# Re-plan of PSUM banks, waits and load order in the set-up phase of a raw two-layer graph network kernel (fused weights, combined weights, bias row)

A Trainium2 kernel in raw Bass, reviewed for correctness before it was run.

## The reference

~~~python
import numpy as np
import jax
import jax.numpy as jnp
def _softmax(x, axis=-1):
    return jax.nn.softmax(x, axis=axis)
def _gelu(x):
    return jax.nn.gelu(x, approximate=True)
def _silu(x):
    return jax.nn.silu(x)
def _sigmoid(x):
    return jax.nn.sigmoid(x)
def _layernorm(x, axis=-1, eps=1e-05):
    m = jnp.mean(x, axis=axis, keepdims=True)
    v = jnp.var(x, axis=axis, keepdims=True)
    return (x - m) / jnp.sqrt(v + eps)
def _scatter_add(tgt, idx, src, axis=0):
    return tgt.at[idx].add(src)
def _segment_sum(src, seg, n):
    return jax.ops.segment_sum(src, seg, n)
kernel_name = 'mk_adj_preln_d2_adj_r2_8ea906'
def setup_inputs(seed: int=0):
    np.random.seed(seed)
    _w = jnp.asarray
    def _rec_inputs():
        import jax
        import jax.numpy as jnp
        _gk = jax.random.key(seed)
        x = -0.0002928 + 1 * jax.random.normal(jax.random.fold_in(_gk, 1), (2048, 256), jnp.float32)
        _w = (1.0 + jnp.arange(2048, dtype=jnp.float32)) ** (-0.5)
        _w = _w / _w.mean()
        _pij = jnp.clip(0.00195312 * _w[:, None] * _w[None, :], 0.0, 1.0)
        _a = jax.random.uniform(jax.random.fold_in(_gk, 2), (2048, 2048)) < _pij
        adj = _a.astype(jnp.int32)
        return (x, adj)
    x, adj = _rec_inputs()
    def _L0_gnn_setup():
        import jax, jax.numpy as jnp
        import numpy as np
        N, D_IN, D_OUT = (4096, 256, 256)
        key = jax.random.key(seed)
        ks = jax.random.split(key, 8)
        scale_in = 1.0 / np.sqrt(D_IN)
        scale_cat = 1.0 / np.sqrt(2 * D_OUT)
        return {'x': jax.random.normal(ks[0], (N, D_IN), dtype=jnp.float32), 'adj': jax.random.randint(ks[1], (N, N), 0, 2, dtype=jnp.int32), 'W_self': jax.random.uniform(ks[2], (D_IN, D_OUT), jnp.float32, -scale_in, scale_in), 'b_self': jax.random.uniform(ks[3], (D_OUT,), jnp.float32, -scale_in, scale_in), 'W_nb': jax.random.uniform(ks[4], (D_IN, D_OUT), jnp.float32, -scale_in, scale_in), 'b_nb': jax.random.uniform(ks[5], (D_OUT,), jnp.float32, -scale_in, scale_in), 'W_comb': jax.random.uniform(ks[6], (2 * D_OUT, D_OUT), jnp.float32, -scale_cat, scale_cat), 'b_comb': jax.random.uniform(ks[7], (D_OUT,), jnp.float32, -scale_cat, scale_cat)}
    _L0_gnn_all = _L0_gnn_setup()
    _L0_gnn_in = {k: v for k, v in _L0_gnn_all.items() if k in ('W_self', 'b_self', 'W_nb', 'b_nb', 'W_comb', 'b_comb')}
    del _L0_gnn_all
    def _L1_gnn_setup():
        import jax, jax.numpy as jnp
        import numpy as np
        N = 2048
        STATE_DIM = 256
        OUTPUT_DIM = 256
        N_STEPS = 5
        W_STD = 0.02
        def _lin_params(key, out_dim, in_dim):
            W = jax.random.normal(key, (out_dim, in_dim), dtype=jnp.float32) * W_STD
            b = jnp.zeros((out_dim,), dtype=jnp.float32)
            return (W, b)
        key = jax.random.key(seed)
        ks = jax.random.split(key, 10)
        prop_state = jax.random.normal(ks[0], (N, STATE_DIM), dtype=jnp.float32)
        A = jax.random.randint(ks[1], (N, N), 0, 2, dtype=jnp.int64)
        in_W, in_b = _lin_params(ks[2], STATE_DIM, STATE_DIM)
        out_W, out_b = _lin_params(ks[3], STATE_DIM, STATE_DIM)
        r_W, r_b = _lin_params(ks[4], STATE_DIM, 3 * STATE_DIM)
        z_W, z_b = _lin_params(ks[5], STATE_DIM, 3 * STATE_DIM)
        h_W, h_b = _lin_params(ks[6], STATE_DIM, 3 * STATE_DIM)
        o1_W, o1_b = _lin_params(ks[7], STATE_DIM, STATE_DIM)
        o2_W, o2_b = _lin_params(ks[8], OUTPUT_DIM, STATE_DIM)
        return {'prop_state': prop_state, 'A': A, 'in_W': in_W, 'in_b': in_b, 'out_W': out_W, 'out_b': out_b, 'r_W': r_W, 'r_b': r_b, 'z_W': z_W, 'z_b': z_b, 'h_W': h_W, 'h_b': h_b, 'o1_W': o1_W, 'o1_b': o1_b, 'o2_W': o2_W, 'o2_b': o2_b}
    _L1_gnn_all = _L1_gnn_setup()
    _L1_gnn_in = {k: v for k, v in _L1_gnn_all.items() if k in ('in_W', 'in_b', 'out_W', 'out_b', 'r_W', 'r_b', 'z_W', 'z_b', 'h_W', 'h_b', 'o1_W', 'o1_b', 'o2_W', 'o2_b')}
    del _L1_gnn_all
    return {'x': x, 'adj': adj, 'L0_gnn_W_self': _L0_gnn_in['W_self'], 'L0_gnn_b_self': _L0_gnn_in['b_self'], 'L0_gnn_W_nb': _L0_gnn_in['W_nb'], 'L0_gnn_b_nb': _L0_gnn_in['b_nb'], 'L0_gnn_W_comb': _L0_gnn_in['W_comb'], 'L0_gnn_b_comb': _L0_gnn_in['b_comb'], 'L1_gnn_in_W': _L1_gnn_in['in_W'], 'L1_gnn_in_b': _L1_gnn_in['in_b'], 'L1_gnn_out_W': _L1_gnn_in['out_W'], 'L1_gnn_out_b': _L1_gnn_in['out_b'], 'L1_gnn_r_W': _L1_gnn_in['r_W'], 'L1_gnn_r_b': _L1_gnn_in['r_b'], 'L1_gnn_z_W': _L1_gnn_in['z_W'], 'L1_gnn_z_b': _L1_gnn_in['z_b'], 'L1_gnn_h_W': _L1_gnn_in['h_W'], 'L1_gnn_h_b': _L1_gnn_in['h_b'], 'L1_gnn_o1_W': _L1_gnn_in['o1_W'], 'L1_gnn_o1_b': _L1_gnn_in['o1_b'], 'L1_gnn_o2_W': _L1_gnn_in['o2_W'], 'L1_gnn_o2_b': _L1_gnn_in['o2_b']}
def reference(x, adj, L0_gnn_W_self, L0_gnn_b_self, L0_gnn_W_nb, L0_gnn_b_nb, L0_gnn_W_comb, L0_gnn_b_comb, L1_gnn_in_W, L1_gnn_in_b, L1_gnn_out_W, L1_gnn_out_b, L1_gnn_r_W, L1_gnn_r_b, L1_gnn_z_W, L1_gnn_z_b, L1_gnn_h_W, L1_gnn_h_b, L1_gnn_o1_W, L1_gnn_o1_b, L1_gnn_o2_W, L1_gnn_o2_b):
    import jax
    import jax.numpy as jnp
    def _L0_gnn_ref(x, adj, W_self, b_self, W_nb, b_nb, W_comb, b_comb):
        import jax, jax.numpy as jnp
        import numpy as np
        N, D_IN, D_OUT = (4096, 256, 256)
        mask = (adj > 0).astype(x.dtype)
        deg = jnp.sum(mask, axis=1, keepdims=True)
        agg = mask @ x / jnp.maximum(deg, 1.0)
        self_f = x @ W_self + b_self
        nb_f = agg @ W_nb + b_nb
        combined = jnp.concatenate([self_f, nb_f], axis=-1)
        out = combined @ W_comb + b_comb
        return jax.nn.relu(out)
    def _L1_gnn_ref(prop_state, A, in_W, in_b, out_W, out_b, r_W, r_b, z_W, z_b, h_W, h_b, o1_W, o1_b, o2_W, o2_b):
        import jax, jax.numpy as jnp
        import numpy as np
        N = 2048
        STATE_DIM = 256
        OUTPUT_DIM = 256
        N_STEPS = 5
        W_STD = 0.02
        def _lin_params(key, out_dim, in_dim):
            W = jax.random.normal(key, (out_dim, in_dim), dtype=jnp.float32) * W_STD
            b = jnp.zeros((out_dim,), dtype=jnp.float32)
            return (W, b)
        Af = A.astype(prop_state.dtype)
        AfT = Af.T
        state = prop_state
        for _ in range(N_STEPS):
            s_in = state @ in_W.T + in_b
            s_out = state @ out_W.T + out_b
            a_in = Af @ s_in
            a_out = AfT @ s_out
            a = jnp.concatenate([a_in, a_out, state], axis=-1)
            r = jax.nn.sigmoid(a @ r_W.T + r_b)
            z = jax.nn.sigmoid(a @ z_W.T + z_b)
            joined = jnp.concatenate([a_in, a_out, r * state], axis=-1)
            h_hat = jnp.tanh(joined @ h_W.T + h_b)
            state = (1.0 - z) * state + z * h_hat
        out = jnp.tanh(state @ o1_W.T + o1_b) @ o2_W.T + o2_b
        return out
    h = jnp.maximum(_layernorm(x, axis=-1), 0.0)
    x = x + _L0_gnn_ref(h, adj, L0_gnn_W_self, L0_gnn_b_self, L0_gnn_W_nb, L0_gnn_b_nb, L0_gnn_W_comb, L0_gnn_b_comb)
    h = jnp.maximum(_layernorm(x, axis=-1), 0.0)
    x = x + _L1_gnn_ref(h, adj, L1_gnn_in_W, L1_gnn_in_b, L1_gnn_out_W, L1_gnn_out_b, L1_gnn_r_W, L1_gnn_r_b, L1_gnn_z_W, L1_gnn_z_b, L1_gnn_h_W, L1_gnn_h_b, L1_gnn_o1_W, L1_gnn_o1_b, L1_gnn_o2_W, L1_gnn_o2_b)
    return x
_drawn_inputs = setup_inputs
def setup_inputs(seed=0):
    import zlib
    import numpy as np
    out = dict(_drawn_inputs(seed))
    spreads = {'L1_gnn_in_b': (0.0, 0.479),
     'L1_gnn_out_b': (0.0, 0.464),
     'L1_gnn_r_b': (0.0, 0.8),
     'L1_gnn_z_b': (0.0, 0.8),
     'L1_gnn_h_b': (0.0, 0.781),
     'L1_gnn_o1_b': (0.0, 0.1),
     'L1_gnn_o2_b': (0.0, 0.1)}
    factors = {'L0_gnn_b_self': 6.031,
     'L0_gnn_b_nb': 5.329,
     'L0_gnn_b_comb': 3.171,
     'L1_gnn_in_W': 4.72,
     'L1_gnn_out_W': 4.379,
     'L1_gnn_r_W': 8.0,
     'L1_gnn_z_W': 8.0}
    for name, (base, spread) in spreads.items():
        noise = np.random.default_rng([zlib.crc32(name.encode()), seed]).standard_normal(out[name].shape)
        drawn = base * np.exp(spread * noise) if base else spread * noise
        out[name] = jnp.asarray(drawn.astype(out[name].dtype))
    for name, factor in factors.items():
        out[name] = (out[name] * factor).astype(out[name].dtype)
    return out
~~~

## The kernel before

This version passed the check below.

Parts that the change does not touch are left out, as marked.

~~~python
import concourse.bass as bass
from concourse import mybir
from contextlib import ExitStack
FP32 = mybir.dt.float32
FP16 = mybir.dt.float16
BF16 = mybir.dt.bfloat16
INT32 = mybir.dt.int32
ALU = mybir.AluOpType
ACT = mybir.ActivationFunctionType
P = 128
N = 2048
D = 256
NT = N // P
FT = D // P
NB = 4
BN = N // NB
BT = BN // P
GATES = 3 * D
KG = 6
STEPS = 5
HALF = NT // 2
M1, M2, M3, M4, M5, M6, M7 = range(7)
PLAIN = (M1, M6, M5, M2, M7, M3, M4)
EARLY = (M1, M2, M6, M5, M7, M3, M4)
LATE = (M1, M5, M2, M6, M3, M7, M4)
GATE = (M1, M5, M6, M2, M7, M3, M4)
FIRST = -2
LOADS = (M1, M6, M5, M2, M7, M3, M4)
SLOTS = 6
PARTS, AT_U2, AT_U3 = 9, 3, 9
ORDER = (0, 2, 1, 3)
LEAVES = ("L11", "L22", "L12", "L21")
SCALE = 2.0 ** 11
EPS = 1e-5
RING = 3
LEAD = 3
C_ID, C_ONE, C_END = 0, P, 2 * P
STAGE_AT = [8, 13, 14]
H2_BANKS = [6, 6, 6, 4]
H2_AT = 12
HIGH_AT = [1, 4, 8]
LOW_AT = [2, 5, 9]
TURN_AT = [4, 7, 10, 12]
WARM = 10
def graph_net(nc, x, adj, w_in, w_out, wg_t, w0_t, w_comb, w_o, cols, b_comb, o2_b, consts, out):
    ctx = ExitStack()
    with ctx:
        def sb(name, shape, dt):
            return ctx.enter_context(nc.sbuf_tensor(name, shape, dt))
        def sem(name):
            return ctx.enter_context(nc.semaphore(name))
        fused_d = nc.dram_tensor("fused_d", [P, 4, GATES], FP32, kind="Internal").ap()
        x1_d = nc.dram_tensor("x1_d", [P, NT, D], FP32, kind="Internal").ap()
        quad_d = nc.dram_tensor("quad_d", [2, 2, 7, P, HALF, BN], FP16, kind="Internal").ap()
        KB = 1024
# ... lines 56 to 58 left out
        def at(name, offset, shape, dt):
            return nc.alloc_sbuf_tensor_at(name, shape, dt, offset=slab_at + offset)
        A = at("A", 0, [P, NB, NT, BN], FP16)
        AT = at("AT", 64 * KB, [P, NB, NT, BN], FP16)
        SN = at("SN", 128 * KB, [P, NT, 2, D], FP16)
        work = at("work", 144 * KB, [P, 16384], mybir.dt.uint8)
        WG = at("WG", 160 * KB, [P, KG, GATES], FP32)
        ST = at("ST", 178 * KB, [P, FT, N], FP32)
        H = at("H", 194 * KB, [P, FT, BN], FP32)
        DR = at("DR", 198 * KB, [P, N], FP16)
# ... lines 69 to 72 left out
        LF = at("LF", 32 * KB, [P, 7, HALF, 2, P], FP16)
# ... lines 74 to 83 left out
        XS = at("XS", 152 * KB, [P, 4, BN], FP32)
# ... lines 85 to 94 left out
        TT = at("TT", 0, [P, 2, 2, BN], FP32)
        wo = at("wo", 8 * KB, [P, 2, 2 * D], FP32)
        ob = at("ob", 12 * KB, [P, D], FP32)
        cst = sb("cst", [P, C_END], FP32)
        id16 = sb("id16", [P, P], FP16)
        col = sb("col", [P, 16], FP32)
# ... lines 101 to 111 left out
        idle16 = work[:, 0:2 * BN].bitcast(FP16)
        xs = SN[:, :, :, :].rearrange("p t s d -> p t (s d)").bitcast(FP32)
        wflat = WG[:, :, :].rearrange("p k n -> p (k n)")
        ring = wflat[:, 0:RING * 1024].bitcast(INT32).rearrange("p (s r w) -> p s r w", s=RING, r=2)
        W12 = wflat[:, 3072:4096].rearrange("p (k n) -> p k n", k=4)
        bias0 = wflat[:, 4096:4096 + D]
        u_tmp = wflat[:, 4096 + D:4096 + 2 * D]
        mask = DR[:, :].rearrange("p (r n) -> p r n", r=4)
# ... lines 120 to 122 left out
        Hf = H[:, :, :].rearrange("p k n -> p (k n)")
        one_col = cst[:, C_ONE:C_ONE + P]
        late = [A[:, c, 8:16, :].rearrange("p t n -> p (t n)").bitcast(FP32) for c in range(4)]
        wgR = [late[w][:, 0:2 * GATES].rearrange("p (k n) -> p k n", k=2) for w in range(2)]
        b_combR = late[0][:, 2 * GATES:2 * GATES + D]
        ioR = late[2][:, 0:4 * D].rearrange("p (w j f) -> p w j f", w=2, j=2)
        w0R = late[2][:, 4 * D:8 * D].rearrange("p (j n) -> p j n", j=2)
        wcR = late[3][:, 0:4 * D].rearrange("p (j n) -> p j n", j=4)
        L0 = late[3][:, 4 * D:4 * D + 4 * P].rearrange("p (k r) -> p k r", k=4)
        h32 = AT[:, 1, :, :].rearrange("p t n -> p (t n)").bitcast(FP32).rearrange("p (t d) -> p t d", t=NT)
        scaled = AT[:, 2, :, :].rearrange("p t n -> p (t n)").bitcast(FP32)[:, 0:4 * GATES].rearrange(
            "p (w j n) -> p w j n", w=2, j=2)
        fusedS = AT[:, 3, :, :].rearrange("p t n -> p (t n)").bitcast(FP32)[:, 0:4 * GATES].rearrange(
            "p (k n) -> p k n", k=4)
        bank = [ctx.enter_context(nc.psum_tensor(f"bank{i}", [P, 512], FP32)) for i in range(8)]
        gate_bank = bank[4:8]
        ld_c, ld_w0, ld_o = sem("ld_c"), sem("ld_w0"), sem("ld_o")
        ld_w = [sem(f"ld_w_{w}") for w in ("in", "out")]
        ld_wj = [sem(f"ld_w_in_rows{j}") for j in range(2)]
        ld_x = [sem(f"ld_x{i}") for i in range(2)]
        ld_ring = [sem(f"ld_ring{i}") for i in range(RING)]
        st_fused, st_x1, st_out = sem("st_fused"), sem("st_x1"), sem("st_out")
        id16_ready = sem("id16_ready")
        left_ready = sem("left_ready")
        fused_ready = sem("fused_ready")
        fused_out = sem("fused_out")
        w12_out = sem("w12_out")
        setup_done = sem("setup_done")
        w12_sum, gsum = sem("w12_sum"), sem("gsum")
        bias_row, bias_out = sem("bias_row"), sem("bias_out")
        warm = sem("warm")
        var_ready, sqrt_ready = sem("var_ready"), sem("sqrt_ready")
        h_ready = sem("h_ready")
        h_hi, h_lo = sem("h_hi"), sem("h_lo")
        hT_ready, hT_act, hT_dve = sem("hT_ready"), sem("hT_act"), sem("hT_dve")
        conv = sem("conv")
        tr_ready = sem("tr_ready")
        at_act, at_dve = sem("at_act"), sem("at_dve")
        mask_ready, mask_used = sem("mask_ready"), sem("mask_used")
        agg_act, agg_dve = sem("agg_act"), sem("agg_dve")
        rdeg_ready = sem("rdeg_ready")
        dense_ready, x1_ready = sem("dense_ready"), sem("x1_ready")
# ... lines 165 to 177 left out
        x_ready = sem("x_ready")
        part_ready, part_act, part_dve = sem("part_ready"), sem("part_act"), sem("part_dve")
        value_ready, squashed = sem("value_ready"), sem("squashed")
        rs2_ready, kept_ready = sem("rs2_ready"), sem("kept_ready")
        own_ready, reset_ready = sem("own_ready"), sem("reset_ready")
        late_sum = sem("late_sum")
        moved, node_ready = sem("moved"), sem("node_ready")
        leaf_ready, leaf_act, leaf_sum = sem("leaf_ready"), sem("leaf_act"), sem("leaf_sum")
        leaf_hi, leaf_lo = sem("leaf_hi"), sem("leaf_lo")
        o1_ready, o1_act, o2_ready, o2_dve = sem("o1_ready"), sem("o1_act"), sem("o2_ready"), sem("o2_dve")
        dve_chain = sem("dve_chain")
        block = ctx.enter_context(nc.Block())
        def quad(m, c, half):
            return m[:, c, :, :].rearrange("p (u h q) n -> p u h (q n)", u=2, h=2)[:, :, half, :]
        def half_banks(g):
            return bank[4 * (g % 2):4 * (g % 2) + 4]
        def x_of(n):
            return (X11, X12, X21, X22) if n >= 0 else first_X[n - FIRST]
        def xt_of(n):
            return (XT2, XT3, XT4) if n >= 0 else first_XT[n - FIRST]
        def xs_of(n):
            return XS if n >= 0 else first_XS
        def rt_of(n):
            return (RT2 if n >= 0 else first_RT2), RT3, RT4
        def bufs_of(n):
            return gate_buf if n >= 0 else first_gate
        def gate_place(n, j, op):
            return (LATE if n == FIRST + 1 and j == 0 else GATE).index(op)
        def place(n, x, op):
            return (EARLY if n % 2 == 0 and x == 0 else PLAIN).index(op)
        def act_place(n, x, what):
            return (("m1", "c11", "m5") if n % 2 == 0 and x == 0 else ("m1", "m5", "c11")).index(what)
        def leaf_tiles(p):
            return [(f, BT * (2 * p + h) + q) for f in range(2) for h in range(2) for q in range(BT)]
        @block.sync
        def _(sp):
            x_v = x.rearrange("(t p) d -> p t d", p=P)
            for j in range(2):
                sp.dma_start(wgR[0][:, j, :], wg_t[j * P:j * P + P, :]).then_inc(ld_wj[j], 16)
                sp.dma_start(ioR[:, 0, j, :], w_in[j * P:j * P + P, :]).then_inc(ld_wj[j], 16)
            sp.dma_start(ioR[:, 1], w_out.rearrange("(j p) f -> p j f", p=P)).then_inc(ld_w[1], 16)
            sp.dma_start(wgR[1], wg_t[D:2 * D, :].rearrange("(k p) n -> p k n", p=P)).then_inc(ld_w[1], 16)
            for h in range(2):
                sp.dma_start(xs[:, 8 * h:8 * h + 8, :], x_v[:, 8 * h:8 * h + 8, :]).then_inc(ld_x[h], 16)
            sp.dma_start(w0R, w0_t.rearrange("(j p) n -> p j n", p=P)).then_inc(ld_w0, 16)
            sp.dma_start(wcR, w_comb.rearrange("(j p) n -> p j n", p=P)).then_inc(ld_w0, 16)
            adj_v = adj.rearrange("(b h r p) (c w) -> b c h p r w", b=NB, h=2, r=2, p=P, c=4)
            for k in range(2 * 4 * NB):
                b, c, h = k // 8, k // 2 % 4, k % 2
                if k >= RING:
                    sp.wait_ge(conv, 2 * (k - RING + 1))
                sp.dma_start(ring[:, k % RING, :, :], adj_v[b, c, h]).then_inc(ld_ring[k % RING], 16)
            sp.wait_ge(conv, 4 * NT)
            sp.wait_ge(at_act, NT * NB // 2)
            sp.wait_ge(at_dve, NT * NB // 2)
            for p in range(2):
# ... lines 234 to 282 left out
        def _(pool):
            pool.wait_ge(ld_c, 48)
            for w in range(2):
                if w == 1:
                    pool.wait_ge(ld_w[1], 32)
                for j in range(2):
                    if w == 0:
                        pool.wait_ge(ld_wj[j], 32)
                    nc.gpsimd.tensor_scalar(scaled[:, w, j, :], wgR[w][:, j, :], col[:, 2 * w + j:2 * w + j + 1], None,
                                            ALU.mult).then_inc(gsum, 1)
                pool.wait_ge(gsum, 3 * w + 2)
                nc.gpsimd.tensor_tensor(scaled[:, w, 0, :], scaled[:, w, 0, :], scaled[:, w, 1, :],
                                        ALU.add).then_inc(gsum, 1)
            pool.wait_ge(fused_out, 8)
            pool.dma_start(fused_d, fusedS).then_inc(st_fused, 16)
            for b in range(NB):
                pool.wait_ge(x1_ready, BT * (b + 1))
                pool.dma_start(x1_d[:, BT * b:BT * b + BT, :], xs[:, BT * b:BT * b + BT, :]).then_inc(st_x1, 16)
        @block.tensor
        def _(pe):
            ident = cst[:, C_ID:C_ID + P]
            def mm(o, l, r, start, stop, again=False):
                return pe.matmul(o, l, r, start=start, stop=stop, skip_group_check=again)
            pe.wait_ge(warm, 2)
            for e in range(WARM):
                mm(bank[7][:, :], idle16[:, 0:P], idle16[:, :], True, True)
            def fuse(e, j):
                w, f = e // 2, e % 2
                for part, (lo, hi) in enumerate(((0, 512), (512, GATES))):
                    last = mm(bank[4 + 2 * (e % 2) + part][:, 0:hi - lo], ioR[:, w, j, f * P:f * P + P],
                              wgR[w][:, j, lo:hi], j == 0, j == 1)
                    if j == 1:
                        last.then_inc(fused_ready, 1)
            for j in range(2):
                pe.wait_ge(ld_wj[j], 32)
                fuse(0, j)
                fuse(1, j)
            pe.wait_ge(ld_w[1], 32)
            for e in range(2, 4):
                pe.wait_ge(fused_out, 2 * (e - 1))
                fuse(e, 0)
                fuse(e, 1)
            def turn_h(b):
                pe.wait_ge(h_ready, b + 1)
                if b == 0:
                    pe.wait_ge(bias_out, 1)
                else:
                    pe.wait_ge(hT_act, b)
                    pe.wait_ge(hT_dve, b)
                for f in range(FT):
                    for q in range(BT):
                        last = pe.transpose(bank[6 + f][:, q * P:q * P + P],
                                            h32[:, BT * b + q, f * P:f * P + P], ident)
                last.then_inc(hT_ready, 1)
            pe.wait_ge(ld_c, 48)
            pe.wait_ge(ld_w0, 32)
            for w in range(2):
                for i in range(2):
                    for j in range(2):
                        last = mm(bank[w][:, i * D:i * D + D], w0R[:, j, w * D + i * P:w * D + i * P + P],
                                  wcR[:, 2 * w + j, :], j == 0, j == 1)
            last.then_inc(w12_sum, 1)
            pe.wait_ge(left_ready, 1)
            pe.wait_ge(fused_out, 8)
            for j in range(4):
                mm(bank[7][:, 0:D], L0[:, j, :], wcR[:, j, :], j == 0, False)
            mm(bank[7][:, 0:D], cst[0:1, C_ONE:C_ONE + P], b_combR[0:1, :], False, True).then_inc(bias_row, 1)
            def bias_column(i):
                if i == 0:
                    pe.wait_ge(gsum, 6)
                w, t = i // 6, i % 6
                last = pe.matmul(bank[2][:, NT + i:NT + i + 1], scaled[:, w, 0, t * P:t * P + P],
                                 cst[:, C_ONE:C_ONE + 1], start=(i == 0), stop=True, skip_group_check=True)
                if i == 11:
                    last.then_inc(setup_done, 1)
            def turn_adj(i):
                b, m = i // NT, i % NT
                pe.wait_ge(conv, 4 * (4 * b + m // 4 + 1))
                if i == 0:
                    pe.wait_ge(id16_ready, 1)
                    pe.wait_ge(fused_out, 8)
                if i >= 3:
                    if i % 2 == 1:
                        pe.wait_ge(at_act, (i - 3) // 2 + 1)
                    else:
                        pe.wait_ge(at_dve, (i - 3) // 2 + 1)
                o = bank[3 + (i + 1) % 3][:, 0:256].bitcast(FP16)
                for q in range(BT):
                    last = pe.transpose(o[:, q * P:q * P + P], A[:, m // BT, BT * b + q, m % BT * P:m % BT * P + P], id16[:, :])
                last.then_inc(tr_ready, 1)
            def mean_sum(i):
                b, m = i // NT, i % NT
                pe.wait_ge(mask_ready, i + 1)
                if m % BT == 0 and b == 0:
                    pe.wait_ge(h_hi, m // BT + 1)
                    pe.wait_ge(h_lo, m // BT + 1)
                if m == 0 and b == 0:
                    pe.wait_ge(w12_out, 1)
                if m == 0 and b > 0:
                    pe.wait_ge(agg_act, b)
                    pe.wait_ge(agg_dve, b)
                    pe.wait_ge(rdeg_ready, b)
                mk = mask[:, i % 4, :]
                for s in range(2):
                    for f in range(FT):
                        mm(bank[f][:, :], hi_lo[:, m, s, f * P:f * P + P], mk, m == 0 and s == 0,
                           m == NT - 1 and s == 1)
                for q in range(BT):
                    last = pe.matmul(bank[2][:, BT * b + q:BT * b + q + 1], mk[:, q * P:q * P + P],
                                     one16[:, 0:1], start=False, stop=(m == NT - 1),
                                     skip_group_check=True)
                last.then_inc(mask_used, 1)
            def dense(b, half):
                if b == 0:
# ... lines 397 to 401 left out
                for q in (2 * half, 2 * half + 1):
# ... lines 403 to 405 left out
                    for f in range(FT):
                        mm(bank[6 + q % 2][:, 0:D], ST[:, f, n0:n0 + P], W12[:, f, :], f == 0, f == 1)
                pe.wait_ge(agg_act, b + 1)
                pe.wait_ge(agg_dve, b + 1)
                for q in (2 * half, 2 * half + 1):
                    o = bank[6 + q % 2]
                    for f in range(FT):
                        last = mm(o[:, D:2 * D], H[:, f, q * P:q * P + P], W12[:, 2 + f, :], f == 0, f == 1)
                    last.then_inc(dense_ready, 1)
            def turn_h2(b):
                pe.wait_ge(h2_ready, b + 1)
                pair = H2_BANKS[b]
                for f in range(FT):
                    for q in range(BT):
                        last = pe.transpose(bank[pair + f][:, q * P:q * P + P], h2[:, q, f * P:f * P + P], ident)
                last.then_inc(h2T_ready, 1)
            for i in range(LEAD):
                turn_adj(i)
# ... lines 424 to 439 left out
            def spread(b, m0, m1):
                def node_tile(m, first, end):
                    for s in range(2):
                        for f in range(FT):
                            l = SN[:, m, s, f * P:f * P + P]
                            start, stop = first and s == 0, end and s == 1
                            mm(half_banks(b)[f][:, :], l, AT[:, b, m, :], start, stop)
                            last = mm(half_banks(b)[2 + f][:, :], l, A[:, b, m, :], start, stop)
                    return last
                node_tile(m0, m0 == 0, False)
                if m0 + 1 < min(m1, NT - 1):
                    with pe.Fori(m0 + 1, min(m1, NT - 1)) as m:
                        node_tile(m, False, False)
                if m1 == NT:
                    last = node_tile(NT - 1, False, True)
                    return last
            def spread_degrees(w):
                for t in range(NT):
                    last = mm(gate_bank[t // BT][:, (t % BT) * P:(t % BT) * P + P], one16[:, :],
                              diag[:, w, t, :], True, True)
                    if t % BT == BT - 1:
                        last.then_inc(deg_ready, 1)
            def leaf(p, op, o):
                f, h = {"L11": (0, 0), "L12": (0, 1), "L22": (1, 1), "L21": (1, 0)}[op]
                for q in range(BT):
                    n0 = (2 * p + h) * BN + q * P
                    last = pe.transpose(o[:, q * P:q * P + P], ST[:, f, n0:n0 + P], ident)
                last.then_inc(leaf_ready, 1)
            def product(n, x, op, o, k0, k1):
                k = 14 * n + 7 * x + LOADS.index(op)
# ... lines 470 to 472 left out
                for t in range(k0, k1):
                    for h in range(2):
                        last = mm(o[:, :], LF[:, op, t, h, :], b[:, t, :],
                                  t == 0 and h == 0 and op in (M1, M5, M6),
                                  t == HALF - 1 and h == 1, True)
                if k1 == HALF:
                    last.then_inc(prod_ready, 1)
            def products(n, x):
                s, p = n // 2, n % 2
# ... lines 482 to 527 left out
            def gate_group(n, j, last_step):
# ... lines 529 to 541 left out
                else:
                    third = {M1: r_state[:, 0, :], M2: r_state[:, 3, :], M3: r_state[:, 2, :],
                             M4: rt4[:, :], M5: r_state[:, 1, :], M6: rt2[:, :], M7: rt3[:, :]}
                def part(op, o, alone=False):
                    for k in range(FT):
                        mm(o[:, :], W7[:, op, j, k, :], right[op][:, k, :],
                           k == 0 and (alone or op in (M1, M5, M6)), False, True)
                    mm(o[:, :], W7[:, op, j, 2, :], third[op], False, True, True).then_inc(part_ready, 1)
                def turn_fresh():
                    if j == 0 and p == 1 and not last_step:
# ... lines 552 to 660 left out
            def out1(b):
# ... lines 662 to 668 left out
                for o in range(2):
                    for f in range(FT):
                        last = mm(bank[2 * (b % 2) + o][:, :], wo[:, f, o * P:o * P + P],
                                  ST[:, f, b * BN:b * BN + BN], f == 0, f == 1)
                    last.then_inc(o1_ready, 1)
            def out2(b):
                pe.wait_ge(o1_act, 2 * (b + 1))
# ... lines 676 to 679 left out
                for q in range(BT):
                    for o in range(2):
                        last = mm(gate_bank[2 * (b % 2) + q // 2][:, (q % 2) * D:(q % 2) * D + D],
                                  TT[:, b % 2, o, q * P:q * P + P], wo[:, o, D:2 * D], o == 0, o == 1)
                    if q % 2 == 1:
                        last.then_inc(o2_ready, 1)
            out1(0)
            for b in range(NB):
# ... lines 688 to 691 left out
        def _(act):
            def copy(o, i, scale=1.0, **kw):
                return nc.scalar.activation(o, i, ACT.Copy, scale=scale, **kw)
            act.dma_start(cst[:, :], consts).then_inc(ld_c, 16)
            act.dma_start(col[:, :], cols).then_inc(ld_c, 16)
            act.dma_start(b_combR[0:1, :], b_comb).then_inc(ld_c, 16)
            def convert(k, r):
                b, c, h = k // 8, k // 2 % 4, k % 2
# ... lines 700 to 704 left out
                t = BT * b + 2 * h + r
                copy(A[:, c, t, :], ring[:, k % RING, r, :],
                     accum_out=degA[:, t, c:c + 1]).then_inc(conv, 1)
            def move_adj(i):
                b, m = i // NT, i % NT
                act.wait_ge(tr_ready, i + 1)
                if i == NT:
                    act.wait_ge(hT_ready, NB)
                    act.wait_ge(h_lo, 4)
                if i == 3 * NT:
                    act.wait_ge(st_fused, 16)
                copy(AT[:, b, m, :], bank[3 + (i + 1) % 3][:, 0:256].bitcast(FP16),
                     accum_out=degT[:, m, b:b + 1]).then_inc(at_act, 1)
            act.wait_ge(warm, 2)
            nc.scalar.activation(nrm[:, 2, 0:1], nrm[:, 3, 0:1], ACT.Sqrt)
            for e in range(4):
                for part, (lo, hi) in enumerate(((0, 512), (512, GATES))):
                    act.wait_ge(fused_ready, 2 * e + part + 1)
                    copy(fusedS[:, e, lo:hi], bank[4 + 2 * (e % 2) + part][:, 0:hi - lo],
                         1.0 / SCALE).then_inc(fused_out, 1)
            act.wait_ge(var_ready, 1)
            nc.scalar.activation(nrm[:, 1, :], nrm[:, 0, :], ACT.Sqrt).then_inc(sqrt_ready, 1)
            for k in range(2):
                for r in range(2):
                    convert(k, r)
            def high(q):
                act.wait_ge(h_ready, q + 1)
                nc.scalar.activation(hi_lo[:, BT * q:BT * q + BT, 0, :], h32[:, BT * q:BT * q + BT, :],
                                     ACT.Relu).then_inc(h_hi, 1)
            def move_h(q):
                act.wait_ge(hT_ready, q + 1)
                nc.scalar.activation(ST[:, 0, q * BN:q * BN + BN], bank[6][:, :], ACT.Relu,
                                     scale=1.0 / SCALE).then_inc(hT_act, 1)
            high(0)
            act.wait_ge(w12_sum, 1)
            for w in range(2):
                ins = copy(W12[:, 2 * w:2 * w + 2, :].rearrange("p k n -> p (k n)"), bank[w][:, :])
            ins.then_inc(w12_out, 1)
            act.wait_ge(bias_row, 1)
            copy(bias0, bank[7][:, 0:D]).then_inc(bias_out, 1)
            def block_end(b):
                def sums():
                    act.wait_ge(mask_used, NT * (b + 1))
                    if b > 0:
                        act.wait_ge(h2T_ready, b)
                        act.wait_ge(sn_lo, b)
                    copy(H[:, 0, :], bank[0][:, :], 1.0 / SCALE).then_inc(agg_act, 1)
                def root():
                    act.wait_ge(var_ready, b + 2)
                    nc.scalar.activation(nrm[:, 1, 0:BT], nrm[:, 0, 0:BT], ACT.Sqrt).then_inc(sqrt_ready, 1)
                def state():
                    act.wait_ge(h2_ready, b + 1)
                    act.wait_ge(st_x1, 16 * (b + 1))
                    copy(SN[:, BT * b:BT * b + BT, 0, :], h2, SCALE).then_inc(sn_hi, 1)
                def turned():
                    act.wait_ge(h2T_ready, b + 1)
                    copy(ST[:, 0, b * BN:b * BN + BN], bank[H2_BANKS[b]][:, :]).then_inc(s_act, 1)
                return sums, root, state, turned
            for i in range(NT * NB):
                k = 2 * (i // 4 + 1) + i % 4 // 2
                if i == 0:
                    move_adj(0)
                if k < 8 * NB:
                    convert(k, i % 2)
                if i % NT == 0 and i:
                    block_end(i // NT - 1)[0]()
                if i % 2 == 0 and i:
                    move_adj(i)
                if i in HIGH_AT:
                    high(HIGH_AT.index(i) + 1)
                if i - LEAD in TURN_AT:
                    move_h(TURN_AT.index(i - LEAD))
                if i >= NT and i % NT in STAGE_AT:
                    block_end(i // NT - 1)[1 + STAGE_AT.index(i % NT)]()
            sums, root, state, turned = block_end(NB - 1)
            for stage in (sums, root, state, turned):
                stage()
            def out_pq(b):
                act.wait_ge(agg_done, b + 1)
                for f in range(FT):
                    copy(first_X[b // 2][b % 2][:, f, :], half_banks(b)[f][:, :]).then_inc(pq_act, 1)
            def leaf_first(i, order, banks):
                p, k0 = i % 2, BT * (i % 2)
                for op in order:
# ... lines 789 to 791 left out
                    o = banks[op][:, :].rearrange("p (q n) -> p q n", q=BT)
                    copy(fresh[op][:, :, :], o).then_inc(leaf_act, 1)
                    copy(LF[:, (M1, M4, M2)[at_op], k0:k0 + BT, 0, :], o, SCALE).then_inc(leaf_hi, 1)
            def leaf_sums(i):
                k0 = BT * (i % 2)
                for count, op, m in ((2, "S2", M6), (1, "S1", M5), (3, "S3", M7), (4, "S4", M3)):
                    act.wait_ge(leaf_sum, 4 * i + count)
                    copy(LF[:, m, k0:k0 + BT, 0, :], fresh[op][:, :, :], SCALE).then_inc(leaf_hi, 1)
            def products(n, x):
                g = 5 * n + x
# ... lines 802 to 806 left out
                def take(what):
                    op, o, i = {"m1": (M1, m1, a), "m5": (M5, m5, c), "c11": (M2, x1f[:, 0, :], a)}[what]
                    act.wait_ge(prod_ready, base + place(n, x, op) + 1)
                    if what == "m5" and x == 1:
                        act.wait_ge(node_ready, 4 * (n - FIRST))
                    copy(o, i[:, :]).then_inc(prod_act, 1)
                if n % 2 == 0 and x == 0:
                    i = 2 * (n // 2) + 1
# ... lines 815 to 825 left out
            def gate_group(n, j, last_step):
# ... lines 827 to 832 left out
                act.wait_ge(part_ready, 7 * done + gate_place(n, j, M1) + 1)
                copy(m1_buf[:, g % 2, :], a[:, :]).then_inc(part_act, 1)
                act.wait_ge(part_ready, 7 * done + gate_place(n, j, M5) + 1)
                if n == FIRST and j == 1:
                    act.wait_ge(sums_out[4], 16 * 4)
                copy(buf[:, 2, :], c[:, :]).then_inc(part_act, 1)
                fresh_here = j == 0 and p == 1 and not last_step
                if fresh_here:
# ... lines 841 to 869 left out
        def _(dve):
            v = nc.vector
            chain = [0]
            def link(ins):
                chain[0] += 1
                ins.then_inc(dve_chain, 1)
                dve.wait_ge(dve_chain, chain[0])
            def row_stats(tiles, base):
                for t in tiles:
                    if base == 0 and len(tiles) == NT and t % 8 == 0:
                        dve.wait_ge(ld_x[t // 8], 16)
                    ins = v.bn_stats(stat[:, t - base, :], xs[:, t, :])
                link(ins)
            def variance(tiles, base):
                for t in tiles:
                    ins = v.bn_aggr(mv[:, t - base, :], stat[:, t - base, :])
                link(ins)
                n = len(tiles)
                v.tensor_scalar(nrm[:, 0, 0:n], mv[:, 0:n, 1], EPS, None, ALU.add).then_inc(var_ready, 1)
            v.memset(idle16, 0.0).then_inc(warm, 1)
            v.memset(nrm[:, 3, 0:1], 1.0).then_inc(warm, 1)
            dve.wait_ge(ld_c, 48)
            link(v.tensor_copy(id16[:, :], cst[:, C_ID:C_ID + P]))
            v.tensor_copy(one16[:, :], cst[:, C_ONE:C_ONE + P]).then_inc(id16_ready, 1)
            for j in range(4):
                ins = v.tensor_scalar(L0[:, j, :], one_col, col[:, 4 + j:5 + j], None, ALU.mult)
            ins.then_inc(left_ready, 1)
            row_stats(range(NT), 0)
            variance(range(NT), 0)
            def newton(n, count):
# ... lines 900 to 905 left out
                link(v.reciprocal(rs, sc))
                return rs
            rs = newton(NT, 1)
            link(v.tensor_scalar(rs, rs, SCALE, None, ALU.mult))
            def normal(q):
                for t in range(BT * q, BT * q + BT):
                    ins = v.tensor_scalar(h32[:, t, :], xs[:, t, :], mv[:, t, 0:1], nrm[:, 3, t:t + 1],
                                          ALU.subtract, ALU.mult)
                ins.then_inc(h_ready, 1)
            def low(q):
                dve.wait_ge(h_ready, q + 1)
# ... lines 917 to 940 left out
                if i >= 4:
                    dve.wait_ge(mask_used, i - 3)
                v.tensor_scalar(mask[:, i % 4, :], AT[:, b, m, :], 0.0, None, ALU.is_gt).then_inc(mask_ready, 1)
            def sums(b):
                dve.wait_ge(mask_used, NT * (b + 1))
                if b > 0:
                    dve.wait_ge(h2T_ready, b)
                    dve.wait_ge(sn_hi, b)
                v.tensor_scalar(H[:, 1, :], bank[1][:, :], 1.0 / SCALE, None, ALU.mult).then_inc(agg_dve, 1)
                tiles = slice(BT * b, BT * b + BT)
                if b == 0:
                    v.tensor_copy(gcol[:, :, :].rearrange("p w t -> p (w t)"), bank[2][:, NT:NT + 12])
                v.tensor_scalar(rdeg[:, tiles], bank[2][:, tiles], 1.0, None, ALU.max).then_inc(rdeg_ready, 1)
                dve.wait_ge(rdeg_ready, b + 1)
                link(v.reciprocal(rdeg[:, tiles], rdeg[:, tiles]))
            def residual(b, half):
                for q in (2 * half, 2 * half + 1):
                    t = BT * b + q
                    o = bank[6 + q % 2]
                    u = u_tmp[:, :]
                    dve.wait_ge(dense_ready, t + 1)
                    link(v.scalar_tensor_tensor(out=u, in0=o[:, D:2 * D], scalar=rdeg[:, t:t + 1], in1=bias0,
                                                op0=ALU.mult, op1=ALU.add))
                    link(v.tensor_tensor(u, u, o[:, 0:D], ALU.add))
                    v.scalar_tensor_tensor(out=xs[:, t, :], in0=u, scalar=0.0, in1=xs[:, t, :],
                                           op0=ALU.max, op1=ALU.add).then_inc(x1_ready, 1)
                    dve.wait_ge(x1_ready, t + 1)
            def normed(b, q0, q1):
                dve.wait_ge(dense_ready, BT * (b + 1))
                for q in range(q0, q1):
                    ins = v.tensor_scalar(h2[:, q, :], xs[:, BT * b + q, :], mv[:, q, 0:1], nrm[:, 3, q:q + 1],
                                          ALU.subtract, ALU.mult)
                if q1 == BT:
                    link(ins)
                    v.tensor_scalar(Hf, Hf, 0.0, None, ALU.max).then_inc(h2_ready, 1)
            def state(b):
# ... lines 977 to 1021 left out
            for w in range(2):
                for t in range(NT):
                    ins = v.tensor_scalar(diag[:, w, t, :], id16[:, :], degs[:, w, t:t + 1], None, ALU.mult)
            ins.then_inc(diag_ready, 1)
            newton(BT, NB + 1)
            normed(NB - 1, 0, BT)
# ... lines 1028 to 1052 left out
            SPLITS = (("L11", M1), ("L22", M4), ("L12", M2), ("S2", M6), ("S1", M5), ("S3", M7), ("S4", M3))
# ... lines 1054 to 1169 left out
            def gate_group(n, j, last_step):
# ... lines 1171 to 1180 left out
                parts = [PARTS * done]
                def step(ins):
                    parts[0] += 1
                    ins.then_inc(part_dve, 1)
                def own_wait():
                    dve.wait_ge(part_dve, parts[0])
# ... lines 1187 to 1304 left out
            for t in range(NT):
                ins = v.tensor_tensor(x1o[:, t, :], x1o[:, t, :], ob[:, :], ALU.add)
            ins.then_inc(dve_chain, 1)
            dve.wait_ge(dve_chain, last_chain + 1)
            for e in range(2 * NB):
# ... lines 1310 to 1314 left out
def kernel(**inputs):
# ... lines 1316 to 1340 left out
    args = [nc.dram_tensor(f"in_{k}", v.shape, mybir.dt.from_np(v.dtype), kind="ExternalInput").ap()
            for k, v in arrays.items()]
    out = nc.dram_tensor("out", (N, D), FP32, kind="ExternalOutput").ap()
# ... lines 1344 to 1347 left out
~~~

## The change

The set-up phase should stall less. The fourth fused product moves to banks 0 and 1, so TensorE need not wait for the second pair to be evacuated. The combined weights move to banks 6 and 7, and the bias row goes into the upper half of bank 2, where VectorE collects it with the degrees at the end of the first block. ScalarE's evacuation of the combined weights is deferred to step 2 of the adjacency loop, and the first half of `x` is loaded earlier so that the layer-norm statistics can start sooner.

~~~diff
--- before.py
+++ after.py
@@ -147,10 +147,9 @@
         fused_ready = sem("fused_ready")
         fused_out = sem("fused_out")
         w12_out = sem("w12_out")
         setup_done = sem("setup_done")
-        w12_sum, gsum = sem("w12_sum"), sem("gsum")
-        bias_row, bias_out = sem("bias_row"), sem("bias_out")
+        w12_sum, gsum, bias_out = sem("w12_sum"), sem("gsum"), sem("bias_out")
         warm = sem("warm")
         var_ready, sqrt_ready = sem("var_ready"), sem("sqrt_ready")
         h_ready = sem("h_ready")
         h_hi, h_lo = sem("h_hi"), sem("h_lo")
@@ -186,8 +185,10 @@
         leaf_hi, leaf_lo = sem("leaf_hi"), sem("leaf_lo")
         o1_ready, o1_act, o2_ready, o2_dve = sem("o1_ready"), sem("o1_act"), sem("o2_ready"), sem("o2_dve")
         dve_chain = sem("dve_chain")
         block = ctx.enter_context(nc.Block())
+        def fuse_bank(e, part):
+            return bank[(4, 6, 4, 0)[e] + part]
         def quad(m, c, half):
             return m[:, c, :, :].rearrange("p (u h q) n -> p u h (q n)", u=2, h=2)[:, :, half, :]
         def half_banks(g):
             return bank[4 * (g % 2):4 * (g % 2) + 4]
@@ -214,12 +215,12 @@
             x_v = x.rearrange("(t p) d -> p t d", p=P)
             for j in range(2):
                 sp.dma_start(wgR[0][:, j, :], wg_t[j * P:j * P + P, :]).then_inc(ld_wj[j], 16)
                 sp.dma_start(ioR[:, 0, j, :], w_in[j * P:j * P + P, :]).then_inc(ld_wj[j], 16)
+            sp.dma_start(xs[:, 0:8, :], x_v[:, 0:8, :]).then_inc(ld_x[0], 16)
             sp.dma_start(ioR[:, 1], w_out.rearrange("(j p) f -> p j f", p=P)).then_inc(ld_w[1], 16)
             sp.dma_start(wgR[1], wg_t[D:2 * D, :].rearrange("(k p) n -> p k n", p=P)).then_inc(ld_w[1], 16)
-            for h in range(2):
-                sp.dma_start(xs[:, 8 * h:8 * h + 8, :], x_v[:, 8 * h:8 * h + 8, :]).then_inc(ld_x[h], 16)
+            sp.dma_start(xs[:, 8:16, :], x_v[:, 8:16, :]).then_inc(ld_x[1], 16)
             sp.dma_start(w0R, w0_t.rearrange("(j p) n -> p j n", p=P)).then_inc(ld_w0, 16)
             sp.dma_start(wcR, w_comb.rearrange("(j p) n -> p j n", p=P)).then_inc(ld_w0, 16)
             adj_v = adj.rearrange("(b h r p) (c w) -> b c h p r w", b=NB, h=2, r=2, p=P, c=4)
             for k in range(2 * 4 * NB):
@@ -308,9 +309,9 @@
                 mm(bank[7][:, :], idle16[:, 0:P], idle16[:, :], True, True)
             def fuse(e, j):
                 w, f = e // 2, e % 2
                 for part, (lo, hi) in enumerate(((0, 512), (512, GATES))):
-                    last = mm(bank[4 + 2 * (e % 2) + part][:, 0:hi - lo], ioR[:, w, j, f * P:f * P + P],
+                    last = mm(fuse_bank(e, part)[:, 0:hi - lo], ioR[:, w, j, f * P:f * P + P],
                               wgR[w][:, j, lo:hi], j == 0, j == 1)
                     if j == 1:
                         last.then_inc(fused_ready, 1)
             for j in range(2):
@@ -318,15 +319,16 @@
                 fuse(0, j)
                 fuse(1, j)
             pe.wait_ge(ld_w[1], 32)
             for e in range(2, 4):
-                pe.wait_ge(fused_out, 2 * (e - 1))
+                if e == 2:
+                    pe.wait_ge(fused_out, 2)
                 fuse(e, 0)
                 fuse(e, 1)
             def turn_h(b):
                 pe.wait_ge(h_ready, b + 1)
                 if b == 0:
-                    pe.wait_ge(bias_out, 1)
+                    pe.wait_ge(w12_out, 1)
                 else:
                     pe.wait_ge(hT_act, b)
                     pe.wait_ge(hT_dve, b)
                 for f in range(FT):
@@ -338,22 +340,21 @@
             pe.wait_ge(ld_w0, 32)
             for w in range(2):
                 for i in range(2):
                     for j in range(2):
-                        last = mm(bank[w][:, i * D:i * D + D], w0R[:, j, w * D + i * P:w * D + i * P + P],
+                        last = mm(bank[6 + w][:, i * D:i * D + D], w0R[:, j, w * D + i * P:w * D + i * P + P],
                                   wcR[:, 2 * w + j, :], j == 0, j == 1)
             last.then_inc(w12_sum, 1)
             pe.wait_ge(left_ready, 1)
-            pe.wait_ge(fused_out, 8)
             for j in range(4):
-                mm(bank[7][:, 0:D], L0[:, j, :], wcR[:, j, :], j == 0, False)
-            mm(bank[7][:, 0:D], cst[0:1, C_ONE:C_ONE + P], b_combR[0:1, :], False, True).then_inc(bias_row, 1)
+                mm(bank[2][:, D:2 * D], L0[:, j, :], wcR[:, j, :], j == 0, False, True)
+            mm(bank[2][:, D:2 * D], cst[0:1, C_ONE:C_ONE + P], b_combR[0:1, :], False, True, True)
             def bias_column(i):
                 if i == 0:
                     pe.wait_ge(gsum, 6)
                 w, t = i // 6, i % 6
                 last = pe.matmul(bank[2][:, NT + i:NT + i + 1], scaled[:, w, 0, t * P:t * P + P],
-                                 cst[:, C_ONE:C_ONE + 1], start=(i == 0), stop=True, skip_group_check=True)
+                                 cst[:, C_ONE:C_ONE + 1], start=False, stop=True, skip_group_check=True)
                 if i == 11:
                     last.then_inc(setup_done, 1)
             def turn_adj(i):
                 b, m = i // NT, i % NT
@@ -375,10 +376,8 @@
                 pe.wait_ge(mask_ready, i + 1)
                 if m % BT == 0 and b == 0:
                     pe.wait_ge(h_hi, m // BT + 1)
                     pe.wait_ge(h_lo, m // BT + 1)
-                if m == 0 and b == 0:
-                    pe.wait_ge(w12_out, 1)
                 if m == 0 and b > 0:
                     pe.wait_ge(agg_act, b)
                     pe.wait_ge(agg_dve, b)
                     pe.wait_ge(rdeg_ready, b)
@@ -719,9 +718,9 @@
             nc.scalar.activation(nrm[:, 2, 0:1], nrm[:, 3, 0:1], ACT.Sqrt)
             for e in range(4):
                 for part, (lo, hi) in enumerate(((0, 512), (512, GATES))):
                     act.wait_ge(fused_ready, 2 * e + part + 1)
-                    copy(fusedS[:, e, lo:hi], bank[4 + 2 * (e % 2) + part][:, 0:hi - lo],
+                    copy(fusedS[:, e, lo:hi], fuse_bank(e, part)[:, 0:hi - lo],
                          1.0 / SCALE).then_inc(fused_out, 1)
             act.wait_ge(var_ready, 1)
             nc.scalar.activation(nrm[:, 1, :], nrm[:, 0, :], ACT.Sqrt).then_inc(sqrt_ready, 1)
             for k in range(2):
@@ -734,15 +733,14 @@
             def move_h(q):
                 act.wait_ge(hT_ready, q + 1)
                 nc.scalar.activation(ST[:, 0, q * BN:q * BN + BN], bank[6][:, :], ACT.Relu,
                                      scale=1.0 / SCALE).then_inc(hT_act, 1)
+            def combined():
+                act.wait_ge(w12_sum, 1)
+                for w in range(2):
+                    ins = copy(W12[:, 2 * w:2 * w + 2, :].rearrange("p k n -> p (k n)"), bank[6 + w][:, :])
+                ins.then_inc(w12_out, 1)
             high(0)
-            act.wait_ge(w12_sum, 1)
-            for w in range(2):
-                ins = copy(W12[:, 2 * w:2 * w + 2, :].rearrange("p k n -> p (k n)"), bank[w][:, :])
-            ins.then_inc(w12_out, 1)
-            act.wait_ge(bias_row, 1)
-            copy(bias0, bank[7][:, 0:D]).then_inc(bias_out, 1)
             def block_end(b):
                 def sums():
                     act.wait_ge(mask_used, NT * (b + 1))
                     if b > 0:
@@ -771,8 +769,10 @@
                 if i % 2 == 0 and i:
                     move_adj(i)
                 if i in HIGH_AT:
                     high(HIGH_AT.index(i) + 1)
+                if i == 2:
+                    combined()
                 if i - LEAD in TURN_AT:
                     move_h(TURN_AT.index(i - LEAD))
                 if i >= NT and i % NT in STAGE_AT:
                     block_end(i // NT - 1)[1 + STAGE_AT.index(i % NT)]()
@@ -949,8 +949,10 @@
                 v.tensor_scalar(H[:, 1, :], bank[1][:, :], 1.0 / SCALE, None, ALU.mult).then_inc(agg_dve, 1)
                 tiles = slice(BT * b, BT * b + BT)
                 if b == 0:
                     v.tensor_copy(gcol[:, :, :].rearrange("p w t -> p (w t)"), bank[2][:, NT:NT + 12])
+                    v.tensor_copy(bias0, bank[2][:, D:2 * D]).then_inc(bias_out, 1)
+                    dve.wait_ge(bias_out, 1)
                 v.tensor_scalar(rdeg[:, tiles], bank[2][:, tiles], 1.0, None, ALU.max).then_inc(rdeg_ready, 1)
                 dve.wait_ge(rdeg_ready, b + 1)
                 link(v.reciprocal(rdeg[:, tiles], rdeg[:, tiles]))
             def residual(b, half):
~~~

## The check

The check is the build for the chip, then a run in the instruction-level simulator with its race detector on. The run must end, and the outputs must be finite and agree with the reference within bounds. The ways it can end:

A. it passes
B. a data race: two accesses to the same memory (SBUF, PSUM or DRAM) that nothing orders, a PSUM bank conflict among them
C. a semaphore race: a wait that different increments can meet, or an increment or clear that is not ordered with a wait and can change what the wait sees
D. deadlock or hang: instructions wait on each other for ever, whether the build finds the cycle, the simulator stops, or the run times out
E. NaN or inf turns up in an output or on the way
F. wrong values: finite, but they differ from the reference by more than the check allows
G. a read of memory that was never written or still holds another tile's data, or an access out of bounds
H. the build refuses the kernel: no space, an operand or instruction that the hardware rules do not allow, or a check of the builder such as low-precision accumulation
I. the chip stops the program with an error

## The review, before the run

**Banks 6 and 7, least trusted.** `fuse_bank` gives e=0 banks 4/5, e=1 banks 6/7, e=2 banks 4/5 and e=3 banks 0/1. ScalarE evacuates them in order and adds one to `fused_out` per part. Its reads of banks 6 and 7 for e=1 are therefore increments 3 and 4.

TensorE's next writer of these banks is now the W12 product: `last = mm(bank[6 + w][:, i * D:i * D + D], ...`. With w=0 and w=1 it fills all 512 columns of both banks.

These are TensorE's waits before that product:
- `warm` 2, both `ld_wj` at 32, and `ld_w[1]` at 32.
- `fused_out` 2, now only under `if e == 2:`.
- `ld_c` 48 and `ld_w0` 32.

`fused_out` 2 proves only that e=0 has left banks 4/5. The old loop also waited for 4 at e=3, and that wait is gone. The old `pe.wait_ge(fused_out, 8)` stood after the W12 product and is removed as well. The next such wait is in `turn_adj(0)`, after the product.

The remaining waits give no indirect order. `ld_w0` comes from DMAs that the sync engine issues without waiting on ScalarE. `ld_c` comes from DMAs that ScalarE issues before any copy. So nothing orders ScalarE's read of `fuse_bank(1, part)` before TensorE's overwrite.

In time, fuse(2), fuse(3) and the late `ld_w0` load probably leave slack, so the values may come out right. It is still an unordered write after read on the same PSUM banks by two engines. The Trainium skill's page on PSUM says software must guard a bank with semaphores because the hardware does not arbitrate. A detector that follows semaphore order should report it. A wait for `fused_out` 4 before the W12 product would close it.

**Banks 0 and 1.** e=3 is their first use. `mean_sum(0)` writes them next, after `turn_adj(0)` has waited for `fused_out` 8 on the same engine. Dropping its `w12_out` wait is safe, since W12 no longer lives there.

**Banks 4 and 5.** e=2 waits for `fused_out` 2. `turn_adj` first touches bank 4 after `fused_out` 8. Safe.

**Banks 6/7 afterwards.** `turn_h(0)` waits for `w12_out`, which the second copy in `combined()` raises. Safe.

**Bank 2.** The bias group's j=0 matmul has `start` set and clears the written-bits of the whole bank. The bias columns (16 to 27) and degree columns (0 to 15) then overwrite on first touch, so `start=False` in `bias_column` is right. The bias row at 256 to 511 is disjoint from them.
- VectorE reads it after `mask_used` 16, and TensorE issued the bias matmuls earlier in program order.
- Block 1's degree matmuls wait for `rdeg_ready` 1, which VectorE raises after waiting for `bias_out`. Safe.

**SBUF.** `bias0` is written by VectorE and read by VectorE after its own `bias_out` wait. It is disjoint from `ring`, `W12` and `u_tmp`. `wcR` and `b_combR` are overwritten by later conversions. By then ScalarE has waited on `tr_ready`, which follows the bias matmuls on TensorE.

**Deadlock.** `combined()` at i=2 waits for `w12_sum`, and TensorE reaches that without needing the loop. `move_adj(2)` needs `tr_ready` 3, which the LEAD transposes supply before `turn_h(0)` can stop on `w12_out`. There is no cycle in the visible code.

**Semaphores.** `bias_out` has one increment, and `bias_row` has no visible use left. `ld_x[0]` and `ld_x[1]` each still get 16.

**Numerics and shapes.** The products, scaling and dtypes are unchanged. The bias row is 256 fp32 values within one bank.

Chances: A 13%, B 78%, C 2%, D 3%, E 0.5%, F 1.5%, G 1%, H 0.5%, I 0.5%.

Forecast: B.

## The result

The version failed with a data race.

~~~text
PsumBankConflict: PSUM bank conflict (core 0): PE WRITE(bank6) and the earlier Activation READ(bank6) both use PSUM bank 6, partitions 0-31, and nothing orders them: the earlier instruction is Activation instruction #7 and engine PE is only synchronized with Activation instructions through #6. Two engines may not access one 2048-byte PSUM bank within the same 32-partition quadrant at the same time, reads included and whether or not their bytes overlap (here partitions 0-127 on Activation and 0-127 on PE): the bank is one single-ported RAM per partition and the hardware does not arbitrate. On trn2 the NEFF runs to completion and NRT reports TRAINIUM_NC_ERROR_TYPE_PSUM_COLLISION (NRT_EXEC_COMPLETED_WITH_ERR, code 1004), a colliding read can return corrupted data and a colliding Activation or DVE write is mostly dropped; measured for every pairing of a PE write, an Activation read or write and a DVE read or write in one block, clean across quadrants and across banks. Order the two with a semaphore wait, or put them on different banks. (neuron-cc's scheduler fences such pairs, in a pass concourse does not run; Tile serializes the accesses to each PSUM bank.)
Prior Instruction I-5281 : ACT Activation wait:S[fused_ready]>=3 out=[dt.float32@AT_50_set+13056:[[16384, 128], [1, 512]]] in=[dt.float32@bank6_set:[[512, 128], [1, 512]], 0, 0.00048828125, 0] func=ActivationFunctionType.Copy  update:S[fused_out]++1
Current Instruction I-547 :  PE Matmult wait:S[ld_w0]>=32 out=[dt.float32@bank6_set:[[512, 128], [1, 256]]] in=[dt.float32@A_49_set+14336:[[16384, 128], [1, 256]], dt.float32@A_49_set+11264:[[16384, 128], [1, 128]]] start_tensor_calc=True stop_tensor_calc=False tile_size=(128, 128) tile_position=(0, 0) 
~~~

## The repair

A later version passed the same check. Against the failing version:

~~~diff
--- before.py
+++ after.py
@@ -332,18 +332,19 @@
                     pe.wait_ge(hT_act, b)
                     pe.wait_ge(hT_dve, b)
                 for f in range(FT):
                     for q in range(BT):
                         last = pe.transpose(bank[6 + f][:, q * P:q * P + P],
                                             h32[:, BT * b + q, f * P:f * P + P], ident)
                 last.then_inc(hT_ready, 1)
             pe.wait_ge(ld_c, 48)
             pe.wait_ge(ld_w0, 32)
+            pe.wait_ge(fused_out, 4)
             for w in range(2):
                 for i in range(2):
                     for j in range(2):
                         last = mm(bank[6 + w][:, i * D:i * D + D], w0R[:, j, w * D + i * P:w * D + i * P + P],
                                   wcR[:, 2 * w + j, :], j == 0, j == 1)
             last.then_inc(w12_sum, 1)
             pe.wait_ge(left_ready, 1)
             for j in range(4):
                 mm(bank[2][:, D:2 * D], L0[:, j, :], wcR[:, j, :], j == 0, False, True)
~~~

## Why

**The fault.** Banks 6 and 7 hold the second fused product (e=1), and the change also gives them to the combined-weights product. Nothing makes TensorE wait, before that product, until ScalarE has read them.

`fuse_bank` returns `bank[(4, 6, 4, 0)[e] + part]`, so e=1 uses banks 6 and 7. ScalarE waits for `fused_ready` at 2·e+part+1 and raises `fused_out` once per copy. Its read of bank 6 therefore waits for `fused_ready` 3 and gives `fused_out` increment 3; the read of bank 7 gives increment 4.

The only `fused_out` wait TensorE reaches before the combined product is `pe.wait_ge(fused_out, 2)`, under `if e == 2:`. It covers the copies out of banks 4 and 5. Then come fuse(2) on banks 4/5, fuse(3) on banks 0/1, and the waits on `ld_c` and `ld_w0`. None of these depends on the ScalarE copies out of banks 6 and 7. The next instruction is `last = mm(bank[6 + w][:, i * D:i * D + D], ...`.

**How the message fits.** The prior instruction is a ScalarE Copy with `wait:S[fused_ready]>=3` from bank 6, which is e=1, part=0. The current one is a TensorE matmul into 256 columns of bank 6 with `start_tensor_calc=True stop_tensor_calc=False` and `wait:S[ld_w0]>=32`. It is the first of the combined product: w=0, i=0, j=0. "only synchronized with Activation instructions through #6" agrees with `fused_out` 2: the second fused copy is #6 and the third is #7.

**Where the order was lost.** The old loop waited `pe.wait_ge(fused_out, 2 * (e - 1))`, which is 4 at e=3. That protected banks 6 and 7 when e=3 reused them. Moving e=3 to banks 0 and 1 made the wait needless for e=3, and it was dropped. The combined product was moved from banks 0/1 to 6/7 in the same change, so it became the next writer of those banks and needed that same count. The old `pe.wait_ge(fused_out, 8)` stood after the combined product, so it could not have served in the new layout either.

**The repair.** It is one line, `pe.wait_ge(fused_out, 4)`, before the combined product. The four increments come from the four copies for e=0 and e=1, so at 4 both banks have been read. One wait covers bank 6 (w=0) and bank 7 (w=1).

It cures the fault, because it puts a true completion dependency between the read and the overwrite. It adds no cycle: `fused_out` 4 needs `warm` 2, which VectorE raises before any wait of its own, and `fused_ready` 4, which TensorE raises in fuse(1, 1), earlier in its own program. The bank plan stays as it was, and the wait is for half of the eight copies. The repair diff holds no other change, so the moved bias row, the deferred `combined()` and the reordered `x` loads passed as they stood.

**Not settled.** The message shows missing order. It does not show whether the read and the write overlapped in time, nor what the values would have been. Bank 7 had the same gap by the code, but the run stopped at bank 6.

## On a chip

It can do harm: the Trainium skill's page on PSUM says that a TensorE write and a ScalarE read of one bank and quadrant at the same time are not arbitrated, that the read can return wrong data, and that the run ends with status 1004. The tool message says the same. Whether the two would overlap here is not shown: fuse(2), fuse(3) and the wait on `ld_w0` come before the write on TensorE.

## The review in hindsight

The review was right and named the exact pair. The deciding step was to number the ScalarE copies: "Its reads of banks 6 and 7 for e=1 are therefore increments 3 and 4." It then listed every TensorE wait before the new writer and found that `fused_out` reached only 2. It also asked whether `ld_w0` or `ld_c` could give the order indirectly, and closed that by who issues those DMAs and what the issuers wait for. Its proposed fix, a wait for `fused_out` 4 before the combined product, is the line of the repair. It rightly kept the possible slack in time apart from the missing order. The other places it called safe were left unchanged by the version that passed.

## What to carry to other kernels

When PSUM banks are reassigned, list for each bank the sequence of writers and readers under the new plan, and find for each new writer the wait that covers the last earlier access by each other engine. A wait deleted because its old user moved away may be needed by the product that moves in. Compare the exact semaphore count with the reader's increment number: here a wait for 2 covered banks 4 and 5, and banks 6 and 7 needed 4. Work placed between the two accesses gives slack in time but by itself no order.
